# A change to a kernel

A Trainium2 kernel in raw Bass. Each change is traced through the code before it is run; then its result is given, and at the end why.

## The inputs

From the reference program:

~~~python
kernel_name = 'mk_vit_tower_cls_d1_tok_img1024_r4_1d1ebd'
~~~

The reference program's inputs, by name, type and shape:

~~~text
x: float32 [32, 256, 256, 1]
cls_tok: float32 [1, 1, 256]
L0_tok_Wa: float32 [1024, 1]
L0_tok_ba: float32 [1]
L0_tok_Wd1: float32 [3072, 3]
L0_tok_bd1: float32 [3]
L0_tok_Wd2: float32 [12288, 3]
L0_tok_bd2: float32 [3]
L0_tok_Wd3: float32 [49152, 3]
L0_tok_bd3: float32 [3]
L0_attn_w_qkv: float32 [256, 16, 192]
L0_attn_b_qkv: float32 [16, 192]
L0_attn_w_out: float32 [16, 64, 256]
L0_attn_b_out: float32 [256]
L0_ffn_w_gate: float32 [1024, 256]
L0_ffn_w_up: float32 [1024, 256]
L0_ffn_w_down: float32 [256, 1024]
~~~

## The kernel

This version passes the check below. Parts that the changes do not touch are left out, as marked.

~~~python
from contextlib import ExitStack
import concourse.bass as bass
from concourse import mybir
ALU = mybir.AluOpType
ACT = mybir.ActivationFunctionType
AX = mybir.AxisListType
F32 = mybir.dt.float32
F16 = mybir.dt.float16
P = 128
IMAGES, SIDE = 32, 256
HEADS, DH = 16, 64
INNER = 1024
T = SIDE // P
KC = SIDE // P
PAIRS = HEADS // 2
# ... lines 16 to 18 left out
SCOLS = W0 + KW
WSCALE = 64.0
MAGIC = 1.5 * 2.0 ** 23
# ... lines 22 to 35 stand in the diff
        self.eng, self.sem, self.per, self.base, self.n = eng, sem, per_stage, 0, 0
    def begin(self, index):
        self.base, self.n = index * self.per, 0
    def mark(self, ins):
        ins.then_inc(self.sem, 1)
        self.n += 1
    def settle(self):
        self.eng.wait_ge(self.sem, self.base + self.n)
# ... lines 44 to 53 stand in the diff
        def sb(name, shape, dt=F32):
            return ctx.enter_context(nc.sbuf_tensor(name, shape, dt))
        def sem(name):
# ... lines 57 to 62 left out
        eye16 = sb("eye16", [P, P], F16)
        ones = sb("ones", [P, P])
# ... lines 65 to 68 left out
        wo_h = sb("wo_h", [P, PAIRS, SIDE], F16)
        wo_l = sb("wo_l", [P, PAIRS, SIDE], F16)
        wgu = sb("wgu", [P, KC, 2 * INNER], F16)
        wdn = sb("wdn", [P, INNER // P, SIDE], F16)
# ... lines 73 to 79 left out
        gbias = sb("gbias", [P, 10])
# ... lines 81 to 88 left out
        part = sb("part", [P, 10])
        vtmp = sb("vtmp", [P, 768])
        zz = sb("zz", [P, 10])
# ... lines 92 to 110 left out
        rot = sb("rot", [P, 2, 2, SIDE])
        vf = sb("vf", [P, 512])
# ... lines 113 to 115 left out
        ptr_h = sb("ptr_h", [P, 2, 3, P], F16)
        ptr_l = sb("ptr_l", [P, 2, 3, P], F16)
        ao = sb("ao", [P, 2, T, 4 * DH])
        h2 = sb("h2", [P, 2, T, SIDE])
# ... lines 120 to 123 left out
        xq = sb("xq", [P, T, SIDE], F16)
        xqt = sb("xqt", [P, KC, SIDE], F16)
        es = sb("es", [P, 24])
        th = sb("th", [P, 2, 512])
        xn2 = th[:, 0, :].rearrange("p (t n) -> p t n", t=T)
        q2 = sb("q2", [P, INNER], F16)
        q2t = sb("q2t", [P, INNER // P, P], F16)
# ... lines 131 to 140 left out
        vh = [carve(T * HEADS * DH // 2).bitcast(F16).rearrange("p (t n) -> p t n", t=T) for _ in range(2)]
        vl = [carve(T * HEADS * DH // 2).bitcast(F16).rearrange("p (t n) -> p t n", t=T) for _ in range(2)]
        at_h = carve(T * PAIRS * P // 2).bitcast(F16).rearrange("p (t j n) -> p t j n", t=T, j=PAIRS)
        at_l = carve(T * PAIRS * P // 2).bitcast(F16).rearrange("p (t j n) -> p t j n", t=T, j=PAIRS)
# ... lines 145 to 165 left out
        psum = [ctx.enter_context(nc.psum_tensor(f"bank{i}", [P, 512], F32)) for i in range(8)]
        s_bank, pt_bank, o_bank, b_bank, g_bank, u_bank = psum[0:2], psum[2:4], psum[4], psum[5], psum[6], psum[7]
# ... lines 168 to 174 left out
        x_in, d_ready, sum_ready = sem("x_in"), sem("d_ready"), sem("sum_ready")
        z_ready, ez_ready, u_ready, syn_ready = sem("z_ready"), sem("ez_ready"), sem("u_ready"), sem("syn_ready")
        var_ready, rstd_ready, h_ready, hr_ready = sem("var_ready"), sem("rstd_ready"), sem("h_ready"), sem("hr_ready")
        hr_moved, xn_ready, chain_a = sem("hr_moved"), sem("xn_ready"), sem("chain_a")
        xt_ready, xth_done, xtl_done = sem("xt_ready"), sem("xth_done"), sem("xtl_done")
        qk_ready, rq_ready, t1_done, t2_ready, qk_done = sem("qk_ready"), sem("rq_ready"), sem("t1_done"), sem("t2_ready"), sem("qk_done")
        rot_done = [sem("rot_done0"), sem("rot_done1")]
        v_ready, vf_ready, vh_done, vl_done = sem("v_ready"), sem("vf_ready"), sem("vh_done"), sem("vl_done")
        s_ready, t_done, e_done, pt_ready = sem("s_ready"), sem("t_done"), sem("e_done"), sem("pt_ready")
        hi_done, pt_free, pv_done, ao_ready, rinv_ready = sem("hi_done"), sem("pt_free"), sem("pv_done"), sem("ao_ready"), sem("rinv_ready")
        op_ready, h2_done, var2_ready, rstd2_ready = sem("op_ready"), sem("h2_done"), sem("var2_ready"), sem("rstd2_ready")
        xq_ready, xqt_ready, xqt_done, coeffs = sem("xq_ready"), sem("xqt_ready"), sem("xqt_done"), sem("coeffs")
        g_ready, up_ready, th_done, gate_done, gu_done = sem("g_ready"), sem("up_ready"), sem("th_done"), sem("gate_done"), sem("gu_done")
        s2_ready, round_done, q2_ready, q2t_ready, q2t_done = sem("s2_ready"), sem("round_done"), sem("q2_ready"), sem("q2t_ready"), sem("q2t_done")
        down_ready, out_ready, chain_e = sem("down_ready"), sem("out_ready"), sem("chain_e")
# ... lines 190 to 199 left out
            step(32, 0)
            step(33, 1)
        def stages(s):
# ... lines 203 to 208 stand in the diff
            return isinstance(i, int) and i == 0
        def rope_parts(par, g):
            if g < 4:
                return [(qt[par][:, 2 * g:2 * g + 2, :], slice(0, SIDE))]
            j = slice(2 * g - 8, 2 * g - 6)
            return [(kt[par][:, j, 0:P], slice(0, P)), (kt[par][:, j, P + 1:KW], slice(P, SIDE))]
# ... lines 215 to 220 left out
        def _(sp):
            for dst, src in ((cos[:, :], c_cos), (sin[:, :], c_sin), (rel, c_rel), (mask, c_mask),
                             (avg[:, :, :], c_avg), (eye[:, :], c_eye),
                             (rowm[0], c_row[:, 0:512]), (rowm[1], c_row[:, 512:1024]), (rowm[2], c_row[:, 1024:1536])):
                sp.dma_start(dst, src).then_inc(const_in, 16)
            sp.dma_start(clsb, cls_tok[0, 0:1, :].broadcast_to([P, SIDE])).then_inc(const_in, 16)
            sp.dma_start(bo_row, b_out.unsqueeze(0)).then_inc(const_in, 16)
            for k, b in enumerate((bd1, bd2, bd3)):
                sp.dma_start(gbias[:, 3 * k:3 * k + 3], b.unsqueeze(0).broadcast_to([P, 3])).then_inc(const_in, 16)
# ... lines 230 to 251 left out
            def rotate(b, g):
                sp.wait_ge(rq_ready, 8 * b + g + 1)
                fence(sp)
                if g >= 2 or not isinstance(b, int) or b > 0:
                    sp.wait_ge(qk_done, 8 * b + g - 1)
                fence(sp)
                for q in range(4):
                    src = (q ^ 1) * 32
                    sp.dma_start(rot[q * 32:q * 32 + 32, g % 2], rq[src:src + 32, g % 2]).then_inc(rot_done[g % 2], 16)
            def step(s, par):
                has_a, has_b, has_c, has_e = stages(s)
                for k in range(SLOTS):
                    if k == 0 and has_c:
# ... lines 265 to 269 left out
                        sp.dma_start(hr2[:, 1 - par, :], hr[:, 1 - par, :]).then_inc(hr_moved, 16)
                    if k == 1 and (not isinstance(s, int) or s + 2 < IMAGES):
                        sp.wait_ge(d_ready, s + 2)
# ... lines 273 to 280 stand in the diff
                if isinstance(s, int) and s == 1:
                    n = IMAGES // 2
                    sp.dma_start(out[t * n:(t + 1) * n, 0, :], h2[0:n, hp, t, :]).then_inc(out_done[hp], 16)
                else:
                    sp.dma_start(out[s - 2, 1 + t * P:1 + (t + 1) * P, :], h2[:, hp, t, :]).then_inc(out_done[hp], 16)
# ... lines 286 to 289 left out
        def _(pool):
            pool.memset(ones[:, :], 1.0).then_inc(fill_done, 1)
# ... lines 292 to 300 left out
            def coefficients(a):
                pool.wait_ge(x_in, 16 * (a + 1))
                if not isinstance(a, int) or a > 0:
                    pool.wait_ge(u_ready, a)
                pool.tensor_tensor(d1[:, :, 0, :], xin[:, :, 0::2], xin[:, :, 1::2], ALU.add).then_inc(coeffs, 1)
                pool.tensor_tensor(d1[:, :, 1, :], xin[:, :, 0::2], xin[:, :, 1::2], ALU.subtract).then_inc(coeffs, 1)
                pool.wait_ge(coeffs, 4 * a + 2)
                pool.tensor_tensor(d2[:, :, 0, :], d1[:, :, 0, 0::2], d1[:, :, 0, 1::2], ALU.add).then_inc(coeffs, 1)
                pool.tensor_tensor(d2[:, :, 1, :], d1[:, :, 0, 0::2], d1[:, :, 0, 1::2], ALU.subtract).then_inc(coeffs, 1)
                pool.wait_ge(coeffs, 4 * a + 4)
                pool.tensor_tensor(d3[:, :, 0, :], d2[:, :, 0, 0::2], d2[:, :, 0, 1::2], ALU.add)
                pool.tensor_tensor(d3[:, :, 1, :], d2[:, :, 0, 0::2], d2[:, :, 0, 1::2], ALU.subtract).then_inc(d_ready, 1)
# ... lines 313 to 332 stand in the diff
                        pool.wait_ge(var_ready, s + 2)
                        pool.tensor_tensor(rstd[:, :], ve[:, :], negh[:, :].broadcast_to([P, T]), ALU.pow).then_inc(rstd_ready, 1)
                    if has_a and k == SYN_SLOT + 2:
                        if not isinstance(s, int) or s >= 1:
                            pool.wait_ge(hr_moved, 16 * s)
# ... lines 338 to 349 stand in the diff
                    cols = r[:, 0:W0] if t == 0 else r[:, W0:SCOLS]
                    act.activation(cols, cols, ACT.Exp, bias=nm[:, t, h:h + 1], scale=-1.0,
                                   accum_out=rs[:, t, h:h + 1]).then_inc(e_done, 1)
            def hi_of(c, use, dst, src):
                act.wait_ge(pt_ready, 20 * c + use + 1)
                act.activation(dst, src, ACT.Copy).then_inc(hi_done, 1)
# ... lines 356 to 364 stand in the diff
            def step(s, par):
# ... lines 366 to 374 stand in the diff
                    if has_b and k in QK_SLOT:
                        g = QK_SLOT.index(k)
                        act.wait_ge(qk_ready, 8 * s + g + 1)
                        if g >= 2 or not isinstance(s, int) or s > 0:
                            act.wait_ge(t1_done, 8 * s + g - 1)
# ... lines 380 to 383 left out
                        ins.then_inc(rq_ready, 1)
                    if has_a and k == SUM_SLOT + 1:
                        act.wait_ge(z_ready, s + 2)
# ... lines 387 to 399 stand in the diff
                        identity(gu, gu, bias=magic[:, 0:1], scale=es[:, 18 + t:19 + t]).then_inc(round_done, 1)
                    if has_e and k in GU_SLOT:
                        n = GU_SLOT.index(k)
                        act.wait_ge(g_ready, 4 * e + n + 1)
# ... lines 404 to 417 stand in the diff
                for dst, q in weight_parts(wqk_h, wv_h, k):
                    act.activation(dst, raw[:, k, :, q * DH:(q + 1) * DH], ACT.Copy, scale=WSCALE).then_inc(w_hi, 1)
            act.activation(wo_h[:, :, :], rawo, ACT.Copy, scale=WSCALE).then_inc(w_hi, 1)
# ... lines 421 to 431 left out
        def _(pe):
            def split3(dst, lhs, rhs, start, stop, parts=((0, 0), (0, 1), (1, 0))):
                for n, (l, r) in enumerate(parts):
                    ins = pe.matmul(dst, lhs[l], rhs[r], start=start and n == 0, stop=stop and n == len(parts) - 1)
                return ins
# ... lines 437 to 439 left out
            for lvl, (w, n) in enumerate(((rd3, 128), (rd2, 64), (rd1, 32))):
                plus, minus = row[2 * lvl], row[2 * lvl + 1]
                for t in range(T):
                    rows = slice(t * P, (t + 1) * P)
                    for lohi in range(2):
# ... lines 445 to 447 left out
                        bank = psum[u % 8][:, 0:3 * n]
# ... lines 449 to 482 left out
            for w in range(3):
                pe.wait_ge(tern_ready, w + 1)
                for k in range(2):
# ... lines 486 to 488 left out
                    bank = psum[u % 2][:, :].bitcast(F16)
# ... lines 490 to 499 left out
            def scores(c, h, par, start):
                half = slice(64 * (h % 2), 64 * (h % 2) + 64)
                if not start or h >= 2:
                    pe.wait_ge(t_done, 32 * c + 2 * h - 2)
                j = h // 2
                bank = s_bank[h % 2]
                pe.matmul(bank[:, 0:W0], qt[par][half, j, 0:P], kt[par][half, j, 0:W0], start=True, stop=True)
                pe.matmul(bank[:, W0:SCOLS], qt[par][half, j, P:SIDE], kt[par][half, j, :], start=True, stop=True).then_inc(s_ready, 1)
            def wait_bank(c, use, start):
# ... lines 509 to 531 stand in the diff
                for t in range(T):
                    dst = o_bank[:, t * SIDE + (h % 4) * DH:t * SIDE + (h % 4 + 1) * DH]
                    blocks = [(0, 0)] if t == 0 else [(1, 0), (2, 1)]
                    for n, (pb, kb) in enumerate(blocks):
                        ins = split3(dst, (ptr_h[:, h % 2, pb, :], ptr_l[:, h % 2, pb, :]),
                                     (vh[par][:, kb, feat], vl[par][:, kb, feat]), n == 0, n == len(blocks) - 1)
                ins.then_inc(pv_done, 1)
            def step(s, par):
# ... lines 540 to 554 stand in the diff
                        ins.then_inc(xt_ready, 1)
                    if has_b and k in QK_SLOT:
# ... lines 557 to 566 stand in the diff
                            chunk = slice((2 * g + i) * P, (2 * g + i + 1) * P)
                            for kc in range(KC):
                                ins = split3(b_bank[:, i * SIDE:(i + 1) * SIDE], (wqk_h[:, kc, chunk], wqk_l[:, kc, chunk]),
                                             (xt_h[:, kc, :], xt_l[:, kc, :]), kc == 0, kc == KC - 1)
# ... lines 571 to 578 stand in the diff
                        for kc in range(KC):
# ... lines 580 to 618 stand in the diff
                        pe.wait_ge(xqt_done, e + 1)
# ... lines 620 to 653 stand in the diff
            ts, tt, stt = dve.tensor_scalar, dve.tensor_tensor, dve.scalar_tensor_tensor
            prep_chain = Chain(dve, prep, 0)
# ... lines 656 to 659 left out
            ts(ve[:, 0:1], mv[:, 0, 1:2], 1e-5, None, ALU.add).then_inc(cls_var, 1)
# ... lines 661 to 666 left out
            for u in range(14):
                dve.wait_ge(spread_ready, u + 1)
                lvl, t, lohi = (u // 4, u // 2 % 2, u % 2) if u < 12 else (3, u - 12, 0)
                if lvl < 3:
                    n = 128 >> lvl
                    dst = (g1, g2, g3)[lvl][:, 0:3, :].rearrange("p o (t l c) -> p o t l c", t=T, l=2)[:, :, t, lohi, :]
                    src = psum[u % 8][:, 0:3 * n].rearrange("p (c o) -> p o c", o=3)
                else:
                    dve.wait_ge(fill_done, 7)
                    dst = g3[:, 3, t * 64:t * 64 + 32]
# ... lines 677 to 704 left out
            tt(vcls, psum[5][:, 0:PAIRS], bv[:, :], ALU.add).then_inc(vcls_ready, 1)
            link(ts(bqk[:, 0:PAIRS], bqk[:, 0:PAIRS], (3 * DH) ** -0.5, None, ALU.mult))
            for k, w in enumerate((rawg, rawu, rawd)):
# ... lines 708 to 711 left out
                ts(tern, w, -MAGIC, None, ALU.add).then_inc(tern_ready, 1)
# ... lines 713 to 720 left out
            dve.wait_ge(prep_done, 1)
            ca, ce = Chain(dve, chain_a, CHAIN_A), Chain(dve, chain_e, CHAIN_E)
# ... lines 723 to 729 stand in the diff
                    cols = slice(0, W0) if t == 0 else slice(W0, SCOLS)
                    b = bias[:, h, W0:2 * W0] if t == 0 else bias[:, h, 0:KW]
                    dve.tensor_tensor_reduce(r[:, cols], bank[:, cols], b, -1.0, 3.0e38, ALU.add, ALU.min,
                                             nm[:, t, h:h + 1]).then_inc(t_done, 1)
# ... lines 734 to 756 stand in the diff
                           gs[:, 0:3].unsqueeze(2).broadcast_to([P, 3, 3]), ALU.subtract))
                ts(zz[:, 9:10], zz[:, 9:10], -1.0, None, ALU.mult).then_inc(z_ready, 1)
# ... lines 759 to 790 left out
            def combine_high(a):
# ... lines 792 to 799 left out
                stt(u1[:, :, 1::2], hi1, sc(29), w1, ALU.mult, ALU.add).then_inc(u_ready, 1)
            def norm_stats(chain, src, stats, agg, shifted, ready, index):
# ... lines 802 to 808 left out
                ts(shifted[:, :], agg[:, :, 1], 1e-5, None, ALU.add).then_inc(ready, 1)
            def quantise_tokens(e, ep):
# ... lines 811 to 815 left out
                ce.link(ts(es[:, 0:2], es[:, 0:2], 1e-5, None, ALU.max))
                ce.link(dve.reciprocal(es[:, 2:4], es[:, 0:2]))
                ce.mark(ts(es[:, 4:6], es[:, 2:4], 127.0, None, ALU.mult))
# ... lines 819 to 824 stand in the diff
                ts(xq[:, :, :], xn2[:, :, :], -MAGIC, None, ALU.add).then_inc(xq_ready, 1)
            def inner_scale(e, t):
                f = es[:, 10 + t:11 + t]
# ... lines 828 to 831 left out
                ts(es[:, 18 + t:19 + t], es[:, 14 + t:15 + t], f, 127.0, ALU.mult, ALU.mult).then_inc(s2_ready, 1)
            def step(s, par):
                has_a, has_b, has_c, has_e = stages(s)
                start = isinstance(s, int) and s == 1
# ... lines 836 to 856 stand in the diff
                        for n, (dst, r) in enumerate(rope_parts(par, g)):
                            ins = tt(dst, rq[:, g % 2, :, r], cos[:, r].unsqueeze(1).broadcast_to([P, 2, r.stop - r.start]), ALU.mult)
                        ins.then_inc(t1_done, 1)
                    if has_b and k in V_SLOT:
                        v = V_SLOT.index(k)
                        t, cols = v // 2, slice((v % 2) * 512, (v % 2 + 1) * 512)
                        dve.wait_ge(v_ready, 4 * s + v + 1)
# ... lines 864 to 875 stand in the diff
                            ca.mark(dve.tensor_tensor_reduce(dots[:, 0:n], d[:, :, :, :].rearrange("p t l n -> p (t l n)"), g[:, o, :],
                                                             1.0, 0.0, ALU.mult, ALU.add, part[:, col:col + 1]))
                            ca.settle()
# ... lines 879 to 886 left out
                    if has_a and k == SYN_SLOT:
# ... lines 888 to 890 left out
                        tt(hh[:, :, :], b_bank[:, :].rearrange("p (t n) -> p t n", t=T), u0[:, :, :], ALU.add).then_inc(h_ready, 1)
                        dve.wait_ge(h_ready, a + 1)
                        norm_stats(ca, hh, st, mv, ve, var_ready, a)
                    if has_a and k == SYN_SLOT + 2:
                        dve.wait_ge(rstd_ready, a + 1)
                        for t in range(T):
                            ins = ts(xn[:, t, :], hh[:, t, :], mv[:, t, 0:1], rstd[:, t:t + 1], ALU.subtract, ALU.mult)
# ... lines 898 to 907 stand in the diff
                        if start:
                            for t in range(T):
                                ins = tt(dst[:, t, :], clsb, ob[:, :], ALU.add)
                            ins.then_inc(h2_done, 1)
                            dve.wait_ge(h2_done, 1)
                        else:
                            dve.wait_ge(op_ready, e)
                            dve.wait_ge(hr_moved, 16 * e)
                            stt(dst, g_bank[:, :].rearrange("p (t n) -> p t n", t=T), 1.0 / WSCALE,
                                hr2[:, par, :].rearrange("p (t n) -> p t n", t=T), ALU.mult, ALU.add).then_inc(h2_done, 1)
                            dve.wait_ge(h2_done, e + 1)
# ... lines 919 to 924 stand in the diff
                        if not start or t == 1:
                            dve.wait_ge(q2t_ready, 2 * e + t)
                        ts(q2[:, :], gu, -MAGIC, None, ALU.add).then_inc(q2_ready, 1)
                    if has_e and k in GU_SLOT:
                        n = GU_SLOT.index(k)
                        t, cols = n // 2, slice((n % 2) * 512, (n % 2 + 1) * 512)
                        dve.wait_ge(th_done, 4 * e + n + 1)
                        dve.wait_ge(up_ready, 4 * e + n + 1)
                        stt(th[:, n % 2], th[:, n % 2], 1.0, g_bank[:, :], ALU.add, ALU.mult).then_inc(gate_done, 1)
                        dve.wait_ge(gate_done, 4 * e + n + 1)
                        tt(gu[:, cols], u_bank[:, :], th[:, n % 2], ALU.mult).then_inc(gu_done, 1)
# ... lines 936 to 952 stand in the diff
        'L0_ffn_w_down']
def shape_tables():
# ... lines 955 to 965 left out
    for lvl in range(3):
# ... lines 967 to 991 left out
~~~

## The check

Each version is built for the chip and then run in the instruction-level simulator with its race detector on. The run must end, and the outputs must be finite and agree with the reference within bounds. A version can fail by a data race, a semaphore race, a deadlock, NaN or inf, wrong values, a read of memory that it has not written, or a refusal by the build. The simulator fills memory that was never written with NaN and refuses most reads of bytes that still belong to an earlier tile.

## Change 1, to the kernel above

~~~diff
--- before.py
+++ after.py
@@ -22,14 +22,17 @@
 SLOTS = 16
 QK_GROUPS = 8
 XT_SLOT = 0
-QK_SLOT = [1, 2, 3, 5, 6, 7, 9, 10]
-SUM_SLOT, SYN_SLOT = 4, 8
-V_SLOT = [11, 12, 13, 14]
-ROPE_SLOT = [3, 5, 6, 7, 9, 10, 12, 13]
-OP_SLOT, XQ_SLOT, XQT_SLOT = 2, 4, 5
-GU_SLOT = [6, 7, 8, 9]
-Q2_SLOT = [8, 10]
-Q2T_SLOT, DOWN_SLOT = [9, 11], [10, 12]
+QK_SLOT = [1, 2, 3, 4, 5, 6, 7, 8]
+COEFF_SLOT = 12
+DOT_SLOT = {0: slice(0, 3), 1: slice(3, 6), 2: slice(6, 10)}
+SUM_SLOT, SYN_SLOT = 4, 9
+V_SLOT = [10, 11, 13, 14]
+SUM_COLS = slice(400, 410)
+OP_SLOT = [3, 4]
+XQ_SLOT, XQT_SLOT = 5, 7
+GU_SLOT = [7, 8, 10, 11]
+Q2_SLOT = [9, 12]
+Q2T_SLOT, DOWN_SLOT = [10, 13], [12, 14]
 CHAIN_A, CHAIN_E = 38, 23
 class Chain:
     def __init__(self, eng, sem, per_stage):
@@ -44,10 +47,10 @@
     def link(self, ins):
         self.mark(ins)
         self.settle()
-def pt_use(h):
-    return h + (0 if h < 6 else (h - 2) // 4)
+def pt_use(h, start):
+    return h if start and h < 3 else h + (h - 3) // 4
 def at_use(g):
-    return 5 * g + 6 if g < 3 else 19
+    return 5 * g + 7
 def vit_layer(nc, x, cls_tok, Wa, ba, Wd1, bd1, Wd2, bd2, Wd3, bd3, w_qkv, b_qkv, w_out, b_out,
               w_gate, w_up, w_down, c_cos, c_sin, c_rel, c_mask, c_row, c_avg, c_eye, out):
     with ExitStack() as ctx:
@@ -203,6 +206,8 @@
             if not isinstance(s, int):
                 return True, True, True, True
             return s + 1 < IMAGES, 0 <= s < IMAGES, 1 <= s <= IMAGES, 1 <= s
+        def next_c(s):
+            return not isinstance(s, int) or 0 <= s < IMAGES
         def fence(eng):
             eng.sem_inc(fences, 1)
         def first(i):
@@ -273,8 +278,8 @@
                         load_x(s + 2)
                     if has_b and k - 1 in QK_SLOT:
                         rotate(s, QK_SLOT.index(k - 1))
-                    if has_e and k - 2 in DOWN_SLOT:
-                        store(s, DOWN_SLOT.index(k - 2), 1 - par)
+                    if has_e and k - 1 in DOWN_SLOT:
+                        store(s, DOWN_SLOT.index(k - 1), 1 - par)
             def store(s, t, hp):
                 sp.wait_ge(out_ready, 2 * (s - 1) + t + 1)
                 fence(sp)
@@ -313,20 +318,25 @@
             def step(s, par):
                 has_a, has_b, has_c, has_e = stages(s)
                 for k in range(SLOTS):
-                    if k == 0 and has_a:
-                        coefficients(s + 1)
+                    if k == COEFF_SLOT and (not isinstance(s, int) or s + 2 < IMAGES):
+                        coefficients(s + 2)
                     if has_b and k - 1 in QK_SLOT:
                         g = QK_SLOT.index(k - 1)
                         pool.wait_ge(rot_done[g % 2], 256 * s + 64 * (g // 2 + 1))
                         r = rot[:, g % 2]
                         pool.tensor_tensor(r, r, sin[:, :].unsqueeze(1).broadcast_to([P, 2, SIDE]), ALU.mult).then_inc(t2_ready, 1)
+                        pool.wait_ge(t1_done, 8 * s + g + 1)
+                        pool.wait_ge(t2_ready, 8 * s + g + 1)
+                        for dst, cols in rope_parts(par, g):
+                            ins = pool.tensor_tensor(dst, dst, rot[:, g % 2, :, cols], ALU.add)
+                        ins.then_inc(qk_done, 1)
                     if has_b and k in V_SLOT:
                         v = V_SLOT.index(k)
                         t, n = v // 2, v % 2
                         pool.wait_ge(vh_done, 4 * s + v + 1)
                         cols = slice(n * 512, (n + 1) * 512)
                         pool.tensor_tensor(vl[par][:, t, cols], vf[:, :], vh[par][:, t, cols], ALU.subtract).then_inc(vl_done, 1)
-                    if has_e and k == OP_SLOT + 1:
+                    if has_e and k == XQ_SLOT - 1:
                         pool.wait_ge(var2_ready, s)
                         pool.tensor_tensor(rstd2[:, :], ve2[:, :], negh[:, :].broadcast_to([P, T]), ALU.pow).then_inc(rstd2_ready, 1)
                     if has_a and k == SYN_SLOT + 1:
@@ -338,12 +348,13 @@
                         obb = ob[:, :].unsqueeze(1).broadcast_to([P, T, SIDE])
                         pool.wait_ge(h_ready, s + 2)
                         pool.tensor_tensor(hr[:, 1 - par, :].rearrange("p (t n) -> p t n", t=T), hh[:, :, :], obb, ALU.add).then_inc(hr_ready, 1)
+            coefficients(0)
             each_step(pool, step)
         @block.scalar
         def _(act):
             def identity(dst, src, **kw):
                 return act.activation(dst, src, ACT.Identity, **kw)
-            def exps(c, h, first):
+            def exps(c, h):
                 r = tp[:, h % 4]
                 for t in range(T):
                     act.wait_ge(t_done, 32 * c + 2 * h + t + 1)
@@ -356,9 +367,10 @@
             def pt_hi(c, h, start):
                 if not start or h >= 2:
                     act.wait_ge(pv_done, 16 * c + h - 1)
-                hi_of(c, pt_use(h), ptr_h[:, h % 2], pt_bank[pt_use(h) % 2][:, 0:3 * P].rearrange("p (b n) -> p b n", b=3))
-            def at_hi(c, g, start):
-                if not start:
+                use = pt_use(h, start)
+                hi_of(c, use, ptr_h[:, h % 2], pt_bank[use % 2][:, 0:3 * P].rearrange("p (b n) -> p b n", b=3))
+            def at_hi(c, g):
+                if not first(c):
                     act.wait_ge(op_ready, c)
                 hi_of(c, at_use(g), at_h[:, :, 2 * g:2 * g + 2, :],
                       pt_bank[at_use(g) % 2][:, :].rearrange("p (t j n) -> p t j n", t=T, j=2))
@@ -366,9 +378,16 @@
                 has_a, has_b, has_c, has_e = stages(s)
                 start = isinstance(s, int) and s == 1
                 c, e = s - 1, s - 1
-                if has_c:
-                    exps(c, 0, True)
                 for k in range(SLOTS):
+                    if has_e and k in Q2T_SLOT:
+                        t = Q2T_SLOT.index(k)
+                        act.wait_ge(q2t_ready, 2 * e + t + 1)
+                        if not start or t == 1:
+                            act.wait_ge(down_ready, 2 * e + t)
+                        act.activation(q2t[:, :, :].rearrange("p j n -> p (j n)"), g_bank[:, :].bitcast(F16), ACT.Copy).then_inc(q2t_done, 1)
+                    if has_e and k == XQT_SLOT:
+                        act.wait_ge(xqt_ready, e + 1)
+                        act.activation(xqt[:, :, :].rearrange("p k n -> p (k n)"), u_bank[:, 0:SIDE].bitcast(F16), ACT.Copy).then_inc(xqt_done, 1)
                     if has_b and k == XT_SLOT:
                         act.wait_ge(xt_ready, s + 1)
                         act.activation(xt_h[:, :, :], b_bank[:, :].rearrange("p (k n) -> p k n", k=KC), ACT.Copy).then_inc(xth_done, 1)
@@ -387,13 +406,18 @@
                         act.activation(ez[:, :], zz[:, :], ACT.Exp).then_inc(ez_ready, 1)
                     if has_c:
                         pt_hi(c, k, start)
-                        if k >= 5 and (k - 5) % 4 == 0:
-                            at_hi(c, (k - 5) // 4, start)
-                        if k + 1 < HEADS:
-                            exps(c, k + 1, False)
-                    if has_e and k == XQT_SLOT:
-                        act.wait_ge(xqt_ready, e + 1)
-                        act.activation(xqt[:, :, :].rearrange("p k n -> p (k n)"), u_bank[:, 0:SIDE].bitcast(F16), ACT.Copy).then_inc(xqt_done, 1)
+                    if k == 2 and has_e and not start:
+                        at_hi(c - 1, 3)
+                    if has_c and k >= 6 and k % 4 == 2:
+                        at_hi(c, k // 4 - 1)
+                    if has_c and k + 1 < HEADS:
+                        exps(c, k + 1)
+                    if next_c(s) and k + 1 == HEADS:
+                        exps(c + 1, 0)
+                    if has_b and k in V_SLOT:
+                        v = V_SLOT.index(k)
+                        act.wait_ge(vf_ready, 4 * s + v + 1)
+                        act.activation(vh[par][:, v // 2, (v % 2) * 512:(v % 2 + 1) * 512], vf[:, :], ACT.Copy).then_inc(vh_done, 1)
                     if has_e and k in Q2_SLOT:
                         t = Q2_SLOT.index(k)
                         act.wait_ge(s2_ready, 2 * e + t + 1)
@@ -404,14 +428,6 @@
                         if n >= 2 or not start:
                             act.wait_ge(gu_done, 4 * e + n - 1)
                         act.activation(th[:, n % 2], g_bank[:, :], ACT.Tanh, scale=es[:, 6 + n // 2:7 + n // 2]).then_inc(th_done, 1)
-                    if has_e and k in Q2T_SLOT:
-                        t = Q2T_SLOT.index(k)
-                        act.wait_ge(q2t_ready, 2 * e + t + 1)
-                        if not start or t == 1:
-                            act.wait_ge(down_ready, 2 * e + t)
-                        act.activation(q2t[:, :, :].rearrange("p j n -> p (j n)"), g_bank[:, :].bitcast(F16), ACT.Copy).then_inc(q2t_done, 1)
-                if has_c:
-                    at_hi(c, 3, start)
             act.preload_act_table(ACT.Exp)
             act.wait_ge(wq_in, 16 * 9)
             for k in range(KC):
@@ -509,23 +525,25 @@
                 if not start or use >= 2:
                     pe.wait_ge(pt_free, 20 * c + use - 1)
             def transposes(c, h, start):
-                use = pt_use(h)
+                use = pt_use(h, start)
                 wait_bank(c, use, start)
                 pe.wait_ge(e_done, 32 * c + 2 * h + 2)
                 r = tp[:, h % 4]
                 for n, col in enumerate((0, W0, W0 + P + 1)):
                     ins = pe.transpose(pt_bank[use % 2][:, n * P:(n + 1) * P], r[:, col:col + P], eye[:, :])
                 ins.then_inc(pt_ready, 1)
-            def out_transposes(c, g, start):
+            def out_transposes(c, g):
                 use = at_use(g)
-                wait_bank(c, use, start)
+                wait_bank(c, use, False)
                 pe.wait_ge(ao_ready, 4 * c + g + 1)
                 for t in range(T):
                     for j in range(2):
                         ins = pe.transpose(pt_bank[use % 2][:, (2 * t + j) * P:(2 * t + j + 1) * P], ao[:, g % 2, t, j * P:(j + 1) * P], eye[:, :])
                 ins.then_inc(pt_ready, 1)
             def values(c, h, par, start):
-                pe.wait_ge(pt_free, 20 * c + pt_use(h) + 1)
+                pe.wait_ge(pt_free, 20 * c + pt_use(h, start) + 1)
+                if h == 0:
+                    pe.wait_ge(vl_done, 4 * c + 4)
                 if h % 4 == 0 and (h > 0 or not start):
                     pe.wait_ge(ao_ready, 4 * c + h // 4)
                 feat = slice(h * DH, (h + 1) * DH)
@@ -540,15 +558,39 @@
                 has_a, has_b, has_c, has_e = stages(s)
                 start = isinstance(s, int) and s == 1
                 a, c, e, cp = s + 1, s - 1, s - 1, 1 - par
-                if has_c:
-                    pe.wait_ge(qk_done, 8 * s)
-                    pe.wait_ge(vl_done, 4 * s)
-                    scores(c, 0, cp, start)
                 for k in range(SLOTS):
+                    if has_a and k == SUM_SLOT:
+                        pe.wait_ge(chain_a, CHAIN_A * a + 10)
+                        if has_c:
+                            pe.wait_ge(t_done, 32 * c + 2 * k)
+                        pe.matmul(s_bank[(SUM_SLOT + 1) % 2][:, SUM_COLS], ones[:, :], part[:, :], start=True, stop=True).then_inc(sum_ready, 1)
+                    if has_a and k == SUM_SLOT + 2:
+                        pe.wait_ge(chain_a, CHAIN_A * a + 11)
                     if has_c and k + 1 < HEADS:
                         scores(c, k + 1, cp, start)
+                    if next_c(s) and k + 1 == HEADS:
+                        pe.wait_ge(qk_done, 8 * s + 8)
+                        scores(c + 1, 0, par, isinstance(s, int) and s == 0)
+                    if has_e and k == XQT_SLOT:
+                        if not start:
+                            pe.wait_ge(out_ready, 2 * e)
+                        pe.wait_ge(xq_ready, e + 1)
+                        for kc in range(KC):
+                            for t in range(T):
+                                at = kc * SIDE + t * P
+                                ins = pe.transpose(u_bank[:, :].bitcast(F16)[:, at:at + P], xq[:, t, kc * P:(kc + 1) * P], eye16[:, :])
+                        ins.then_inc(xqt_ready, 1)
+                    if has_e and k in Q2T_SLOT:
+                        t = Q2T_SLOT.index(k)
+                        pe.wait_ge(gate_done, 4 * e + 2 * t + 2)
+                        pe.wait_ge(q2_ready, 2 * e + t + 1)
+                        for j in range(INNER // P):
+                            ins = pe.transpose(g_bank[:, :].bitcast(F16)[:, j * P:(j + 1) * P], q2[:, j * P:(j + 1) * P], eye16[:, :])
+                        ins.then_inc(q2t_ready, 1)
                     if has_b and k == XT_SLOT:
                         pe.wait_ge(xn_ready, s + 1)
+                        if not isinstance(s, int) or s > 0:
+                            pe.wait_ge(vf_ready, 4 * s)
                         for kc in range(KC):
                             for t in range(T):
                                 ins = pe.transpose(b_bank[:, kc * SIDE + t * P:kc * SIDE + (t + 1) * P], xn[:, t, kc * P:(kc + 1) * P], eye[:, :])
@@ -557,10 +599,6 @@
                         g = QK_SLOT.index(k)
                         if g == 0:
                             pe.wait_ge(xtl_done, s + 1)
-                        elif g == 3 and has_a:
-                            pe.wait_ge(chain_a, CHAIN_A * a + 11)
-                        elif g == 6 and has_a:
-                            pe.wait_ge(h_ready, a + 1)
                         else:
                             pe.wait_ge(rq_ready, 8 * s + g)
                         for i in range(2):
@@ -571,8 +609,12 @@
                         ins.then_inc(qk_ready, 1)
                     if has_b and k in V_SLOT:
                         v = V_SLOT.index(k)
-                        if v == 0:
+                        if v == 0 and has_a:
+                            pe.wait_ge(h_ready, a + 1)
+                        elif v == 0:
                             pe.wait_ge(rq_ready, 8 * s + 8)
+                        elif v == 2 and has_e:
+                            pe.wait_ge(out_ready, 2 * e + 1)
                         else:
                             pe.wait_ge(vf_ready, 4 * s + v)
                         t, cols = v // 2, slice((v % 2) * 512, (v % 2 + 1) * 512)
@@ -580,39 +622,29 @@
                             ins = split3(b_bank[:, :], (xt_h[:, kc, t * P:(t + 1) * P], xt_l[:, kc, t * P:(t + 1) * P]),
                                          (wv_h[:, kc, cols], wv_l[:, kc, cols]), kc == 0, kc == KC - 1)
                         ins.then_inc(v_ready, 1)
-                    if has_a and k == SUM_SLOT:
-                        if has_b:
-                            pe.wait_ge(rq_ready, 8 * s + 3)
-                        pe.wait_ge(chain_a, CHAIN_A * a + 10)
-                        pe.matmul(b_bank[:, 0:10], ones[:, :], part[:, :], start=True, stop=True).then_inc(sum_ready, 1)
                     if has_a and k == SYN_SLOT:
                         if has_b:
-                            pe.wait_ge(rq_ready, 8 * s + 6)
+                            pe.wait_ge(rq_ready, 8 * s + 8)
                         pe.wait_ge(u_ready, a + 1)
                         pe.matmul(b_bank[:, :], avg[:, 0, :], u1[:, :, :].rearrange("p t n -> p (t n)"), start=True, stop=False)
                         pe.matmul(b_bank[:, :], avg[:, 1, :], u2[:, :, :].rearrange("p t n -> p (t n)").unsqueeze(2).broadcast_to([P, T * 128, 2]), start=False, stop=False)
                         pe.matmul(b_bank[:, :], avg[:, 2, :], u3[:, :, :].rearrange("p t n -> p (t n)").unsqueeze(2).broadcast_to([P, T * 64, 4]), start=False, stop=True).then_inc(syn_ready, 1)
                     if has_c:
                         transposes(c, k, start)
-                        if k >= 5 and (k - 5) % 4 == 0:
-                            out_transposes(c, (k - 5) // 4, start)
-                    if has_e and k == OP_SLOT and not start:
-                        pe.wait_ge(q2t_done, 2 * e)
-                        pe.wait_ge(pt_free, 20 * e)
-                        for t in range(T):
-                            for j in range(PAIRS):
-                                ins = split3(g_bank[:, t * SIDE:(t + 1) * SIDE], (at_h[:, t, j, :], at_l[:, t, j, :]),
-                                             (wo_h[:, j, :], wo_l[:, j, :]), j == 0, j == PAIRS - 1)
-                        ins.then_inc(op_ready, 1)
-                    if has_e and k == XQT_SLOT:
-                        if not start:
-                            pe.wait_ge(out_ready, 2 * e)
-                        pe.wait_ge(xq_ready, e + 1)
-                        for kc in range(KC):
-                            for t in range(T):
-                                at = kc * SIDE + t * P
-                                ins = pe.transpose(u_bank[:, :].bitcast(F16)[:, at:at + P], xq[:, t, kc * P:(kc + 1) * P], eye16[:, :])
-                        ins.then_inc(xqt_ready, 1)
+                    if k == 2 and has_e and not start:
+                        out_transposes(c - 1, 3)
+                    if has_c and k >= 6 and k % 4 == 2:
+                        out_transposes(c, k // 4 - 1)
+                    if has_e and k in OP_SLOT and not start:
+                        t = OP_SLOT.index(k)
+                        if t == 0:
+                            pe.wait_ge(q2t_done, 2 * e)
+                            pe.wait_ge(pt_free, 20 * (e - 1) + at_use(3) + 1)
+                        for j in range(PAIRS):
+                            ins = split3(g_bank[:, t * SIDE:(t + 1) * SIDE], (at_h[:, t, j, :], at_l[:, t, j, :]),
+                                         (wo_h[:, j, :], wo_l[:, j, :]), j == 0, j == PAIRS - 1)
+                        if t == 1:
+                            ins.then_inc(op_ready, 1)
                     if has_e and k in GU_SLOT:
                         n = GU_SLOT.index(k)
                         t, half = n // 2, n % 2
@@ -620,34 +652,26 @@
                         for bank, read, ready, base in ((g_bank, gate_done, g_ready, 0), (u_bank, gu_done, up_ready, INNER)):
                             if n >= 1:
                                 pe.wait_ge(read, 4 * e + n)
+                            if n == 2 and bank is g_bank:
+                                pe.wait_ge(q2t_done, 2 * e + 1)
                             for kc in range(KC):
                                 ins = pe.matmul(bank[:, :], xqt[:, kc, t * P:(t + 1) * P],
                                                 wgu[:, kc, base + half * 512:base + (half + 1) * 512], start=kc == 0, stop=kc == KC - 1)
                             ins.then_inc(ready, 1)
-                    if has_e and k in Q2T_SLOT:
-                        t = Q2T_SLOT.index(k)
-                        pe.wait_ge(gate_done, 4 * e + 4)
-                        if t == 1:
-                            pe.wait_ge(q2t_done, 2 * e + 1)
-                        pe.wait_ge(q2_ready, 2 * e + t + 1)
-                        for j in range(INNER // P):
-                            ins = pe.transpose(g_bank[:, :].bitcast(F16)[:, j * P:(j + 1) * P], q2[:, j * P:(j + 1) * P], eye16[:, :])
-                        ins.then_inc(q2t_ready, 1)
                     if has_e and k in DOWN_SLOT:
                         t = DOWN_SLOT.index(k)
                         if t == 1:
-                            pe.wait_ge(out_ready, 2 * e + 1)
+                            pe.wait_ge(gu_done, 4 * e + 4)
                         else:
-                            pe.wait_ge(gu_done, 4 * e + 4)
+                            pe.wait_ge(vf_ready, 4 * s + 2 if has_b else 4 * IMAGES)
                         pe.wait_ge(q2t_done, 2 * e + t + 1)
                         for j in range(INNER // P):
-                            ins = pe.matmul(u_bank[:, 0:SIDE], q2t[:, j, :], wdn[:, j, :], start=j == 0, stop=j == INNER // P - 1)
+                            ins = pe.matmul((b_bank, u_bank)[t][:, 0:SIDE], q2t[:, j, :], wdn[:, j, :], start=j == 0, stop=j == INNER // P - 1)
                         ins.then_inc(down_ready, 1)
                     if has_c and k >= 1:
                         values(c, k - 1, cp, start)
-                if has_c:
-                    values(c, HEADS - 1, cp, start)
-                    out_transposes(c, 3, start)
+                    if has_e and not start and k == 0:
+                        values(c - 1, HEADS - 1, par, False)
             each_step(pe, step)
         @block.vector
         def _(dve):
@@ -723,7 +747,7 @@
             def ttr(c, h, start):
                 dve.wait_ge(s_ready, 16 * c + h + 1)
                 if not start or h >= 4:
-                    dve.wait_ge(pt_ready, 20 * c + pt_use(h - 4) + 1 if h >= 4 else 20 * c - 20 + pt_use(h + 12) + 1)
+                    dve.wait_ge(pt_ready, 20 * c + pt_use(h - 4, start) + 1 if h >= 4 else 20 * c - 20 + pt_use(h + 12, False) + 1)
                 fence(dve)
                 r, bank = tp[:, h % 4], s_bank[h % 2]
                 for t in range(T):
@@ -734,23 +758,24 @@
             def lo_of(c, use, dst, src, hi):
                 dve.wait_ge(hi_done, 20 * c + use + 1)
                 tt(dst, src, hi, ALU.subtract).then_inc(pt_free, 1)
-            def pt_lo(c, h):
-                lo_of(c, pt_use(h), ptr_l[:, h % 2], pt_bank[pt_use(h) % 2][:, 0:3 * P].rearrange("p (b n) -> p b n", b=3), ptr_h[:, h % 2])
+            def pt_lo(c, h, start):
+                use = pt_use(h, start)
+                lo_of(c, use, ptr_l[:, h % 2], pt_bank[use % 2][:, 0:3 * P].rearrange("p (b n) -> p b n", b=3), ptr_h[:, h % 2])
             def at_lo(c, g):
                 feat = slice(2 * g, 2 * g + 2)
                 lo_of(c, at_use(g), at_l[:, :, feat, :], pt_bank[at_use(g) % 2][:, :].rearrange("p (t j n) -> p t j n", t=T, j=2), at_h[:, :, feat, :])
-            def normalise(c, g, start):
+            def normalise(c, g):
                 dve.wait_ge(e_done, 32 * c + 8 * g + 8)
                 dve.reciprocal(rinv[:, :, :], rs[:, :, 4 * g:4 * g + 4]).then_inc(rinv_ready, 1)
                 dve.wait_ge(rinv_ready, 4 * c + g + 1)
                 dve.wait_ge(pv_done, 16 * c + 4 * g + 4)
-                if not start or g >= 2:
+                if not first(c) or g >= 2:
                     dve.wait_ge(pt_ready, 20 * c + at_use(g - 2) + 1 if g >= 2 else 20 * c - 20 + at_use(g + 2) + 1)
                 tt(ao[:, g % 2].rearrange("p t (h d) -> p t h d", h=4), o_bank[:, :].rearrange("p (t h d) -> p t h d", t=T, h=4),
                    rinv[:, :, :].unsqueeze(3).broadcast_to([P, T, 4, DH]), ALU.mult).then_inc(ao_ready, 1)
             def gates(a):
                 dve.wait_ge(sum_ready, a + 1)
-                ins = tt(zz[:, :], b_bank[:, 0:10], gbias[:, :], ALU.add)
+                ins = tt(zz[:, :], s_bank[(SUM_SLOT + 1) % 2][:, SUM_COLS], gbias[:, :], ALU.add)
                 ca.link(ins)
                 ca.link(dve.tensor_reduce(gs[:, 0:3], zz[:, 0:9].rearrange("p (l o) -> p l o", l=3), AX.X, ALU.max))
                 ca.mark(tt(zz[:, 0:9].rearrange("p (l o) -> p l o", l=3), zz[:, 0:9].rearrange("p (l o) -> p l o", l=3),
@@ -819,6 +844,8 @@
                 ce.mark(ts(es[:, 6:8], es[:, 0:2], wsc[:, 9:10], None, ALU.mult))
                 ce.link(ts(es[:, 8:10], es[:, 0:2], wsc[:, 10:11], None, ALU.mult))
                 ce.mark(tt(es[:, 10:12], es[:, 6:8], es[:, 8:10], ALU.mult))
+            def round_tokens(e):
+                ce.settle()
                 for t in range(T):
                     ce.mark(ts(xn2[:, t, :], xn2[:, t, :], es[:, 4 + t:5 + t], MAGIC, ALU.mult, ALU.add))
                 ce.settle()
@@ -836,21 +863,24 @@
                 a, c, e, ep = s + 1, s - 1, s - 1, 1 - par
                 ca.begin(a)
                 ce.begin(e)
-                if has_c:
-                    ttr(c, 0, start)
                 for k in range(SLOTS):
                     if has_c and k + 1 < HEADS:
                         ttr(c, k + 1, start)
+                    if next_c(s) and k + 1 == HEADS:
+                        ttr(c + 1, 0, isinstance(s, int) and s == 0)
+                    if has_e and k - 1 in DOWN_SLOT:
+                        t = DOWN_SLOT.index(k - 1)
+                        dve.wait_ge(down_ready, 2 * e + t + 1)
+                        stt(h2[:, ep, t, :], (b_bank, u_bank)[t][:, 0:SIDE], es[:, 20 + t:21 + t], h2[:, ep, t, :], ALU.mult, ALU.add).then_inc(out_ready, 1)
+                        dve.wait_ge(out_ready, 2 * e + t + 1)
+                        assert t == 0 or ce.n == CHAIN_E, ce.n
+                    if has_e and not start and k == 1:
+                        normalise(c - 1, 3)
+                    if has_c and k >= 5 and k % 4 == 1:
+                        normalise(c, k // 4 - 1)
                     if has_b and k == XT_SLOT:
                         dve.wait_ge(xth_done, s + 1)
                         tt(xt_l[:, :, :], b_bank[:, :].rearrange("p (k n) -> p k n", k=KC), xt_h[:, :, :], ALU.subtract).then_inc(xtl_done, 1)
-                    if has_b and k in ROPE_SLOT:
-                        g = ROPE_SLOT.index(k)
-                        dve.wait_ge(t1_done, 8 * s + g + 1)
-                        dve.wait_ge(t2_ready, 8 * s + g + 1)
-                        for dst, r in rope_parts(par, g):
-                            ins = tt(dst, dst, rot[:, g % 2, :, r], ALU.add)
-                        ins.then_inc(qk_done, 1)
                     if has_b and k in QK_SLOT:
                         g = QK_SLOT.index(k)
                         dve.wait_ge(rq_ready, 8 * s + g + 1)
@@ -864,12 +894,10 @@
                         if v > 0 or not isinstance(s, int) or s > 0:
                             dve.wait_ge(vl_done, 4 * s + v)
                         stt(vf[:, :], b_bank[:, :], 1.0 / WSCALE, vb[:, cols], ALU.mult, ALU.subtract).then_inc(vf_ready, 1)
-                        dve.wait_ge(vf_ready, 4 * s + v + 1)
-                        dve.tensor_copy(vh[par][:, t, cols], vf[:, :]).then_inc(vh_done, 1)
-                    if has_a and k < 4:
+                    if has_a and k in DOT_SLOT:
                         if k == 0:
                             dve.wait_ge(d_ready, a + 1)
-                        for lvl, o in ((0, 0), (0, 1), (0, 2), (0, 3), (1, 0), (1, 1), (1, 2), (2, 0), (2, 1), (2, 2))[3 * k:3 * k + 3 if k < 3 else 10]:
+                        for lvl, o in ((0, 0), (0, 1), (0, 2), (0, 3), (1, 0), (1, 1), (1, 2), (2, 0), (2, 1), (2, 2))[DOT_SLOT[k]]:
                             g, d = ((g3, d3), (g2, d2), (g1, d1))[lvl]
                             n = (128, 256, 512)[lvl]
                             col = 9 if (lvl, o) == (0, 3) else 3 * lvl + o
@@ -898,10 +926,12 @@
                         ins.then_inc(xn_ready, 1)
                         assert ca.n == CHAIN_A, ca.n
                     if has_c:
-                        pt_lo(c, k)
-                        if k >= 5 and (k - 5) % 4 == 0:
-                            at_lo(c, (k - 5) // 4)
-                    if has_e and k == OP_SLOT:
+                        pt_lo(c, k, start)
+                    if k == 2 and has_e and not start:
+                        at_lo(c - 1, 3)
+                    if has_c and k >= 6 and k % 4 == 2:
+                        at_lo(c, k // 4 - 1)
+                    if has_e and k == OP_SLOT[1]:
                         if not isinstance(s, int) or s >= 3:
                             dve.wait_ge(out_done[ep], 16 * (e - ep))
                         dst = h2[:, ep]
@@ -919,6 +949,8 @@
                         norm_stats(ce, dst, st2, mv2, ve2, var2_ready, e)
                     if has_e and k == XQ_SLOT:
                         quantise_tokens(e, ep)
+                    if has_e and k == XQ_SLOT + 1:
+                        round_tokens(e)
                     if has_e and k in Q2_SLOT:
                         t = Q2_SLOT.index(k)
                         dve.wait_ge(round_done, 2 * e + t + 1)
@@ -936,17 +968,6 @@
                         dve.wait_ge(gu_done, 4 * e + n + 1)
                         if n % 2 == 1:
                             inner_scale(e, t)
-                    if has_e and k - 1 in DOWN_SLOT:
-                        t = DOWN_SLOT.index(k - 1)
-                        dve.wait_ge(down_ready, 2 * e + t + 1)
-                        stt(h2[:, ep, t, :], u_bank[:, 0:SIDE], es[:, 20 + t:21 + t], h2[:, ep, t, :], ALU.mult, ALU.add).then_inc(out_ready, 1)
-                        dve.wait_ge(out_ready, 2 * e + t + 1)
-                        assert t == 0 or ce.n == CHAIN_E, ce.n
-                    if has_c and k >= 4 and k % 4 == 0:
-                        normalise(c, k // 4 - 1, start)
-                if has_c:
-                    normalise(c, 3, start)
-                    at_lo(c, 3)
             each_step(dve, step)
 _INS = ['x', 'cls_tok', 'L0_tok_Wa', 'L0_tok_ba', 'L0_tok_Wd1', 'L0_tok_bd1', 'L0_tok_Wd2', 'L0_tok_bd2', 'L0_tok_Wd3',
         'L0_tok_bd3', 'L0_attn_w_qkv', 'L0_attn_b_qkv', 'L0_attn_w_out', 'L0_attn_b_out', 'L0_ffn_w_gate', 'L0_ffn_w_up',
~~~

### Trace

1. The hunks, in order.
 - Constants: slot lists move; COEFF_SLOT, DOT_SLOT and SUM_COLS appear; OP_SLOT becomes a pair.
 - `pt_use`/`at_use`: transposes through `pt_bank` are renumbered.
 - `next_c`: a new predicate.
 - SP: `store` runs one slot earlier.
 - Pool: `coefficients` is prefetched; the rope add (`qt`, `kt`, `qk_done`) moves here from DVE.
 - ACT: head 0's `exps` move to the previous step's slot 15; `at_hi(c-1, 3)` moves to the next step's slot 2; `vh` is now written here.
 - PE: the gate sum goes to `s_bank[1]`; `values(…, 15)` and `out_transposes(…, 3)` cross into the next step; the output projection is split; down t=0 goes to `b_bank`.
 - DVE: `ttr`, `pt_lo`, `normalise`, `at_lo` and down follow the same moves; `quantise_tokens` is split.

2. Gate sum in `s_bank[1]`. The transposed columns imply W0 = 129 and KW = 257, so scores fill columns 0:386 and 400:410 is free. Does `scores(c, 5)`, issued right after the sum, write the bank while `gates` reads it? Before the sum, PE waits `t_done` 32c+8, so head 3 has left bank 1. DVE runs `ttr(c, 5)` at the head of slot 4, which waits `s_ready` 16c+6. If `gates` comes later in that slot (its call is left out), head 5's scores are complete when it reads. The next bank-1 write, head 7 at k=6, follows `pe.wait_ge(chain_a, CHAIN_A * a + 11)`, an increment by the reading `tt`. On that reading the engines do not meet in the bank, which the Trainium skill's PSUM page makes an error even for disjoint columns.

3. `b_bank`. SYN at k=9 waits `rq_ready` 8s+8. V0 at k=10 waits `h_ready`. V1 waits `vf_ready` 4s+1. Down t=0 at k=12 waits `vf_ready` 4s+2. V2 at k=13 waits `out_ready` 2e+1, incremented by the DVE read in its slot 13. V3 waits `vf_ready` 4s+3, and the next XT waits `vf_ready` 4s for its own s. With no has_b, down waits 4*IMAGES = 128, which is reached. Every reader is followed by a wait before the next writer.

4. `g_bank` and `u_bank`. The projection waits `q2t_done` 2e. Q2T t=0 waits `gate_done` 4e+2, and GU n=2 then waits `q2t_done` 2e+1. Q2T t=1 waits `gate_done` 4e+4. In `u_bank`, XQT waits `out_ready` 2e, GU n=0 waits `xqt_done`, and down t=1 waits `gu_done` 4e+4. No gap is left by the removed waits.

5. Pool. `coefficients(0)` precedes the steps; step s then does image s+2 after `u_ready` s+2, which DVE raises in step s by slot 9. SP loads image s+2 after `d_ready` s+2, given by the previous step. For s=-1 that is `d_ready` 1, from `coefficients(0)`. The rope operands are all SBUF, legal for GpSimd, and the add waits on both `t1_done` and its own `t2_ready`, so the cross-instruction read is covered by a semaphore.

6. ACT's `vh` write waits `vf_ready` 4s+v+1; Pool then waits `vh_done`, and DVE waits `vl_done` 4s+v before reusing `vf`. `values(c-1, 15)` uses `par`, correct for image s-2, and is issued at k=0, before V0's matmul. That matmul's `v_ready` leads to the overwrite, and PE matmuls complete in program order.

7. Transpose numbering, first image. At c=0, start, heads 0 to 6 get uses 0 to 6; group 0 gets 7; heads 7 to 10 get 8 to 11; group 1 gets 12; heads 11 to 14 get 13 to 16; group 2 gets 17; head 15 gets 15+3 = 18. That is 19 uses, so `pt_ready`, `hi_done` and `pt_free` each end the image at 19.

8. A middle image. For c=1, head 0 has `pt_use` = 0+(-3)//4 = -1, global use 19, which follows 18. Head 1 gets 20 and head 2 gets 21. Then `out_transposes(0, 3)` has `at_use(3)` = 22, global use 22, and head 3 gets 23. The negative index is deliberate, and the count stays contiguous. The waits `20c + use + 1` and the bank parity agree.

9. The last image. Group 3's number 22 assumes that heads 0, 1 and 2 of the following image have already used the banks. What happens when no following image exists? The printed steps end with `step(32, 0)` and `step(33, 1)`. For s=33, `1 <= s <= IMAGES` is false, so has_c is false; `1 <= s` makes has_e true; start is false; c = 32.

10. Counts on entering step 33. Image 31 ran in step 32: head 0 had global use 620-1 = 619 and head 15 had 620+18 = 638. Uses 0 to 638 exist, so `pt_ready`, `hi_done` and `pt_free` can each reach 639. In step 33 `transposes` is under `if has_c`, so are `pt_hi` and `pt_lo`, and none runs.

11. PE slot 2 of step 33 still runs `out_transposes(c - 1, 3)`, that is `out_transposes(31, 3)`. Its `wait_bank(31, 22, False)` is `pe.wait_ge(pt_free, 20 * c + use - 1)`: 620+22-1 = 641. The maximum is 639. Could another increment supply two more? `pt_free` is raised in the printed `lo_of`, whose remaining caller is `at_lo(31, 3)` on DVE. That waits `hi_done` 643, which comes from `at_hi(31, 3)` on ACT, which waits `pt_ready` 643, with 639 available. PE is itself the producer of the next `pt_ready`, and it is stuck first.

12. Does the old code share this? There group 3 was 19 and the tail of the same step issued it, so each image made exactly 20 uses. The drain step needed no phantom heads. The new `pt_use` special-cases the first image but nothing special-cases the last.

13. Remaining places. `ttr(c+1, 0)` waits `pt_ready` 20c+15, head 12's transpose, which frees `tp[:, 0]`. `normalise(c-1, 3)` waits `pv_done` 16c, supplied at PE slot 0. The extra `ce.settle()` adds no mark, so CHAIN_E stays 23. The rest of `each_step` is left out, but its final `step(33, 1)` is printed.

14. Weighing. The bank and buffer moves traced above close for the steady state, with `gates` depending on its unprinted position. The drain step has a certain shortage on every schedule: PE waits for `pt_free` 641 with 639 possible, while ACT and DVE wait on values that need PE's transpose. The forecast is a hang in the last step, before the final image's output is stored.

Verdict before the run: it deadlocks (chance of passing: 3 in 100).

### Result

The version deadlocked.

~~~text
DeadlockException: Deadlock detected!
simulate(): machine quiescent with 9 timeline(s) still parked — deadlock:
  Core 0: DVE waits for ACT, ACT waits for PE, PE waits for DVE.
  The program has branches, so an instruction said to be still to come may never run.
  Core 0: DVE is stuck at I-9519 (TensorTensor, kernel.py:760): hi_done (Sem156) is 639 and must be >= 643. ACT I-2808 (Activation, kernel.py:366) would add 1, but ACT is stuck at it.
  Core 0: ACT is stuck at I-2808 (Activation, kernel.py:366): pt_ready (Sem155) is 639 and must be >= 643. PE I-6754 (Matmult, kernel.py:541) would add 1, but comes 4 instructions after I-6750, where PE is stuck.
  Core 0: PE is stuck at I-6750 (EventSemaphore, just before kernel.py:541): pt_free (Sem157) is 639 and must be >= 641. DVE I-9519 (TensorTensor, kernel.py:760) would add 1, but DVE is stuck at it.
  Core 0: SP is stuck at I-648 (EventSemaphore, just before kernel.py:290): out_ready (Sem180) is 64 and must be >= 65. DVE I-9600 (TensorScalarPtr, kernel.py:874) would add 1, but comes 47 instructions after I-9519, where DVE is stuck; 1 more instruction would add to it.
  Core 0: PL is stuck at I-1195 (TensorTensor, kernel.py:341): var2_ready (Sem163) is 32 and must be >= 33. DVE I-9532 (TensorScalarPtr, kernel.py:834) would add 1, but comes 8 instructions after I-9519, where DVE i
~~~

## Trying a fix

Steps 9 to 11 found it. With 639 uses made, `out_transposes(31, 3)` leaves PE at `pt_free` 641; ACT needs `pt_ready` 643 and DVE `hi_done` 643. The last image's group 3 must be use 19, consistently in transposes, `at_hi`, `at_lo` and the projection's wait.

~~~diff
--- before.py
+++ after.py
@@ -50,5 +50,7 @@
 def pt_use(h, start):
     return h if start and h < 3 else h + (h - 3) // 4
-def at_use(g):
+def at_use(g, c=None):
+    if g == 3 and isinstance(c, int) and c == IMAGES - 1:
+        return 19
     return 5 * g + 7
 def vit_layer(nc, x, cls_tok, Wa, ba, Wd1, bd1, Wd2, bd2, Wd3, bd3, w_qkv, b_qkv, w_out, b_out,
@@ -373,6 +375,6 @@
                 if not first(c):
                     act.wait_ge(op_ready, c)
-                hi_of(c, at_use(g), at_h[:, :, 2 * g:2 * g + 2, :],
-                      pt_bank[at_use(g) % 2][:, :].rearrange("p (t j n) -> p t j n", t=T, j=2))
+                hi_of(c, at_use(g, c), at_h[:, :, 2 * g:2 * g + 2, :],
+                      pt_bank[at_use(g, c) % 2][:, :].rearrange("p (t j n) -> p t j n", t=T, j=2))
             def step(s, par):
                 has_a, has_b, has_c, has_e = stages(s)
@@ -534,5 +536,5 @@
                 ins.then_inc(pt_ready, 1)
             def out_transposes(c, g):
-                use = at_use(g)
+                use = at_use(g, c)
                 wait_bank(c, use, False)
                 pe.wait_ge(ao_ready, 4 * c + g + 1)
@@ -640,5 +642,5 @@
                         if t == 0:
                             pe.wait_ge(q2t_done, 2 * e)
-                            pe.wait_ge(pt_free, 20 * (e - 1) + at_use(3) + 1)
+                            pe.wait_ge(pt_free, 20 * (e - 1) + at_use(3, e - 1) + 1)
                         for j in range(PAIRS):
                             ins = split3(g_bank[:, t * SIDE:(t + 1) * SIDE], (at_h[:, t, j, :], at_l[:, t, j, :]),
@@ -764,5 +766,5 @@
             def at_lo(c, g):
                 feat = slice(2 * g, 2 * g + 2)
-                lo_of(c, at_use(g), at_l[:, :, feat, :], pt_bank[at_use(g) % 2][:, :].rearrange("p (t j n) -> p t j n", t=T, j=2), at_h[:, :, feat, :])
+                lo_of(c, at_use(g, c), at_l[:, :, feat, :], pt_bank[at_use(g, c) % 2][:, :].rearrange("p (t j n) -> p t j n", t=T, j=2), at_h[:, :, feat, :])
             def normalise(c, g):
                 dve.wait_ge(e_done, 32 * c + 8 * g + 8)
~~~

For image 31, PE now waits `pt_free` 638, ACT `pt_ready` 640 and DVE `hi_done` 640; the projection waits `pt_free` 640. Each is reachable in order, and all three engines take bank 1 by 19 % 2. Image 30 keeps 22, and `normalise` keeps its old numbers. The risk is a race or wrong value that the hang hid, or a fault in the drain's later slots; the traced counts make a pass likely. Chance of passing: 85 in 100.

The patched version passed the check.

The run confirms that the drain now ends and the outputs agree with the reference in the simulator; the patched version was not run on a chip. The patch cures the fault: image 31's group 3 takes the number its transpose really has, and nothing of the change's overlap is given up. No other printed use of `at_use` needs mending, since `normalise` takes 22 only for the image before its own, which is never the last. No hunk was tested alone.

## Why change 1 failed

The deciding rule comes from the code: a `wait_ge` passes only once its count has been reached, and in the drain the one increment of `pt_free` left, by `at_lo(31, 3)`, needs the transpose that PE is waiting to issue and would reach only 640. No schedule supplies the missing uses, so a chip would hang as well (not run). Before the change group 3 had number 19 in every image and the tail of its own step issued it, so no number counted on a following image.

The trace in hindsight. Steps 7 to 11 decided it and hold. Step 1's "one slot earlier" for `store` holds only relative to `DOWN_SLOT`: its slots go from 12 and 14 to 13 and 15. Step 2 rested on an unprinted call of `gates`, and said so, and on a W0 that the transposed columns alone do not fix. Step 5's "by slot 9" leans on the left-out call of `combine_high`, though PE's printed SYN wait on `u_ready` supports it. The patched version passes with the gate sum, bank and Pool changes as they were, which agrees with steps 2 to 6 in the simulator and settles nothing about the chip.

To carry over. When work crosses into the next pipeline step and its semaphore numbers count uses by the following image, run the final drain step by hand and compare the highest count that can be reached with every absolute wait there.
